# A change to a kernel

A Trainium2 kernel in raw Bass. Each change is traced through the code before it is run; then its result is given, and at the end why.

## The inputs

From the reference program:

~~~python
kernel_name = 'mk_gnn_preln_d4_gnn_r32_b6d6f2'
~~~

The reference program's inputs, by name, type and shape:

~~~text
x: float32 [3125, 128]
src: int32 [53125]
dst: int32 [53125]
edge_weight: float32 [53125]
L0_gnn_W: float32 [128, 256]
L0_gnn_b: float32 [128]
L1_gnn_W1: float32 [257, 128]
L1_gnn_b1: float32 [128]
L1_gnn_W2: float32 [128, 128]
L1_gnn_b2: float32 [128]
L1_gnn_U1: float32 [256, 128]
L1_gnn_c1: float32 [128]
L1_gnn_U2: float32 [128, 128]
L1_gnn_c2: float32 [128]
L2_gnn_W_emb: float32 [128, 128]
L2_gnn_b_emb: float32 [128]
L2_gnn_W1: float32 [128, 256]
L2_gnn_att_src1: float32 [2, 128]
L2_gnn_att_dst1: float32 [2, 128]
L2_gnn_b1: float32 [256]
L2_gnn_W2: float32 [256, 128]
L2_gnn_att_src2: float32 [1, 128]
L2_gnn_att_dst2: float32 [1, 128]
L2_gnn_b2: float32 [128]
L3_gnn_Wl1: float32 [128, 128]
L3_gnn_bl1: float32 [128]
L3_gnn_Wr1: float32 [128, 128]
L3_gnn_Wl2: float32 [128, 128]
L3_gnn_bl2: float32 [128]
L3_gnn_Wr2: float32 [128, 128]
~~~

## The kernel

This version passes the check below. Parts that the changes do not touch are left out, as marked.

~~~python
from contextlib import ExitStack
import numpy as np
import concourse.bass as bass
from concourse import mybir
N, D, E = 3125, 128, 53125
P = 125
W = N // P
EDGES = 128
TILES = -(-E // EDGES)
STEPS = TILES + W - 1
SK, SJ = 110, 4
Q = 20
QW = -(-N // Q)
NP = QW * Q
CSTEPS = TILES + QW - 1
CK, CJ = 52, 11
GCN_ROUNDS, GCN_STEPS, CNT_PER_ROUND = 44, 10, 13
TABLES = 5
GE = TABLES * EDGES
MSG_ROUNDS, MSG_SLOTS, HALF = 55, 8, 4
SUM_BANKS = (1, 2, 3, 6)
POOL_SLOTS = (1,)
GROUP = 5
GROUPS = W // GROUP
GC = GROUP * P
# ... lines 26 to 31 stand in the diff
ALU = mybir.AluOpType
ACT = mybir.ActivationFunctionType
AX = mybir.AxisListType
RMAX = bass.bass_isa.ReduceOp.max
STAGES = (("steps", SJ), ("counts", CJ),
          ("gcn_hT", GROUPS), ("gcn_aT", GROUPS), ("gcn_out", GROUPS),
          ("msg_hT", GROUPS), ("msg_P", GROUPS), ("msg_Q", GROUPS),
          ("msg_aT", GROUPS), ("msg_u", GROUPS), ("msg_out", GROUPS),
          ("gat_hT", GROUPS), ("gat_emb", GROUPS), ("gat_eT", GROUPS), ("gat_x0", GROUPS), ("gat_x1", GROUPS),
# ... lines 41 to 44 left out
def before(stage):
    n = 0
    for name, rounds in STAGES:
        if name == stage:
            return n
        n += rounds
    raise KeyError(stage)
def after(stage):
    return before(stage) + dict(STAGES)[stage]
def gnn(nc, a, out):
    ctx = ExitStack()
    with ctx:
        def sb(name, shape, dt=f32):
            return ctx.enter_context(nc.sbuf_tensor(name, shape, dt))
        sems = {}
        def sig(name):
            if name not in sems:
                sems[name] = ctx.enter_context(nc.semaphore(name))
            return sems[name]
        def dram(name, shape, dt=f32):
            return nc.dram_tensor(name, shape, dt).ap()
        win_d, cwin_d = dram("win_d", [STEPS], i32), dram("cwin_d", [CSTEPS], i32)
        dl_d, pen_d, w_d, src_d = (dram(n, [STEPS, EDGES]) for n in ("dl_d", "pen_d", "w_d", "src_d"))
# ... lines 68 to 78 stand in the diff
        K = sb("K", [128, W, NP], f16)
        U = sb("U", [128, 11100])
        ident = sb("ident", [128, 128])
        ramp = sb("ramp", [128, 128])
        keys = sb("keys", [128, W * Q], f16)
        pidx = sb("pidx", [128, 1])
        wts = sb("wts", [128, 8, D])
        bias = sb("bias", [128, 9, D])
        bcol = sb("bcol", [128, 2])
        scal = sb("scal", [128, 16])
# ... lines 89 to 92 left out
        KA = K[:, KEEP:, :].rearrange("p b d -> p (b d)").bitcast(f32)
        def carve(arena, words):
            at = [0]
            def take(*shape, dt=f32):
                size = int(np.prod(shape))
                need = size if dt in (f32, i32) else -(-size // 2)
                assert at[0] + need <= words, (at[0], need, words)
                v = arena[:, at[0]:at[0] + need]
                at[0] += need
                if dt is not f32:
                    v = v.bitcast(dt)[:, 0:size]
                if len(shape) == 2:
                    v = v.rearrange("p (a b) -> p a b", a=shape[0])
                elif len(shape) == 3:
# ... lines 107 to 109 left out
        UWORDS, KWORDS = 11100, (W - KEEP) * NP // 2
        take = carve(U, UWORDS)
# ... lines 112 to 116 left out
        KEY, SLO = take(CSTEPS, dt=f16), take(CSTEPS, dt=f16)
# ... lines 118 to 120 left out
        rows = take(TABLES, D)
        slohot = take(2, 128, dt=f16)
        cnt = take(3, W * Q, dt=f16)
        take = carve(U, UWORDS)
# ... lines 125 to 132 left out
        khot = take(2, W * Q, dt=f16)
        take = carve(rowv_all, 4 * W)
        take(2 * W)
        again, spare = take(TABLES), take(1)
# ... lines 137 to 157 left out
        take = carve(U, UWORDS)
        xw = take(W, D + 1)
        cols = take(12, W)
        AB = [take(2, GC) for _ in range(2)]
        zs = take(GROUP, GC)
        yg = take(GROUP, D)
        att = take(2, D)
        take = carve(U, UWORDS)
        take(W * (D + 1) + 12 * W + 4 * GC)
        ATT_T = take(W * D)
# ... lines 168 to 180 stand in the diff
            return pairs_of_banks[n % 2]
        KB = K[:, 0:KEEP, :].rearrange("p b d -> p (b d)").bitcast(f32)
        take = carve(KB, KEEP * NP // 2)
        X0, T0 = (take(W * D) for _ in range(2))
        H0 = HN[:, :, :].rearrange("p w d -> p (w d)")
        gathered = [sig(f"gathered{n}") for n in range(MSG_SLOTS)]
        tabled = [sig(f"tabled{n}") for n in range(TABLES)]
        block = ctx.enter_context(nc.Block())
        def wide(v):
            return v[0:P, 0:W * D].rearrange("p (w d) -> p w d", w=W)
        def over_features(v):
            return v.unsqueeze(2).to_broadcast([P, W, D])
        def over_windows(v):
            return v.unsqueeze(1).to_broadcast([P, W, D])
        @block.sync
        def _(sp):
            def loads(name, *pairs):
                for dst, src in pairs:
                    sp.dma_start(dst, src).then_inc(sig(name), 16)
            loads("x_in", (wide(X0), nodes(a["x"])))
            loads("sched_in", (tl_i[0:SK], a["last"].partition_broadcast(SK)),
                  (tl_f[3][0:SK], a["tiles"].partition_broadcast(SK)))
            loads("consts_in", (pidx[:, :], a["pidx"]), (ident[:, :], a["ident"]), (earlier, a["earlier"]),
                  (spare, a["spare"]), (keys[:, :], a["keys"]), (ramp[:, :], a["ramp"]))
            sp.wait_ge(sig("bias_zero"), 1)
            for t in range(TABLES):
                for w0 in range(0, W, 9):
                    w1 = min(w0 + 9, W)
                    loads("tables_zero", (sum_d[t][w0 * P:w1 * P].rearrange("(w p) d -> p w d", p=P), bias[0:P, 0:w1 - w0]))
# ... lines 210 to 214 left out
            sp.wait_ge(sig("h_made"), 1)
            loads("h0_out", (nodes(h0_d), wide(H0)))
# ... lines 217 to 221 left out
            def edge_rows(q, half):
                part = lambda v: v[bass.ds(q * TABLES, TABLES), :].rearrange("s e -> (s e)")
# ... lines 224 to 228 left out
            with sp.Fori(1, GCN_ROUNDS) as r:
                for half in range(2):
                    sp.wait_ge(sig("summed"), r * GCN_STEPS + half * TABLES)
# ... lines 232 to 239 left out
            sp.wait_ge(sig("summed"), STEPS + TABLES)
# ... lines 241 to 243 left out
            loads("wts_in", *[(bias[0:P, n, :], a[b].partition_broadcast(P)) for n, b in enumerate(vectors)])
            loads("wts_in", (bcol[:, 0:1], a["L1_b1"]), (bcol[:, 1:2], a["L1_c1"]))
            for t in range(TABLES):
                sp.wait_ge(tabled[t], 16 * (STEPS // TABLES + 2))
            sp.wait_ge(sig("k_out2"), 16)
            loads("nb0_in", (wide(Y), nodes(sum_d[0][0:N])))
            for t in range(1, TABLES):
# ... lines 251 to 254 left out
                loads(f"nb{t}_in", (wide((H, T)[t % 2]), nodes(sum_d[t][0:N])))
            sp.wait_ge(sig("k_out0"), 16)
            loads("x_in", (wide(X), nodes(a["x"])))
# ... lines 258 to 260 left out
            sp.wait_ge(sig("dense_copied"), after("msg_P"))
            loads("p_out", (nodes(p_d), wide(Y)))
            def message_rows(q, half):
                part = lambda v: v[bass.ds(q * HALF, HALF), :].rearrange("s e -> (s e)")
                sp.dma_start(dlb[half][0:P], part(dl_d).partition_broadcast(P)).then_inc(sig(f"rows_in{half}"), 16)
                sp.dma_start(mrhs[half][P:P + 1], part(w_d).unsqueeze(0)).then_inc(sig(f"rows_in{half}"), 16)
            def segment_rows(q, half):
                sp.dma_start(penb[half], pen_d[bass.ds(q * HALF, HALF), :].rearrange("s e -> (s e)")
# ... lines 269 to 283 left out
            loads("x_out", (nodes(x_d), wide(X)))
            for n, stage in ((5, "msg_out"), (4, "gat_emb"), (2, "gat_eT"), (0, None), (3, "gat_x1")):
                if stage:
                    sp.wait_ge(sig("dense_copied"), after(stage))
# ... lines 288 to 290 left out
            loads("xw_out", (nodes(xw1_d), wide(H)))
# ... lines 292 to 294 left out
            def store_out(sp, u, g):
                sp.wait_ge(sig("outs_free"), u * GROUPS + g + 1)
                loads("o_out", (o_d[u][g * GC:(g + 1) * GC, :].rearrange("(w p) d -> p w d", p=P), yg[0:P]))
            for u in range(3):
                if u == 1:
                    sp.wait_ge(sig("outs_ready"), GROUPS * u)
                    loads("xw_in", (xw[0:P, :, 0:D], nodes(xw1_d)))
# ... lines 302 to 305 left out
                sp.wait_ge(sig("dense_copied"), after(f"rows{u}"))
# ... lines 307 to 309 left out
                for g in range(GROUPS):
                    if g > 1:
                        sp.wait_ge(sig("min_ready"), (u * GROUPS + g - 1) * W)
                    loads(f"ab_in{g % 2}", (AB[g % 2][0:P], rows_d[u][:, g * GC:(g + 1) * GC].unsqueeze(0).to_broadcast([P, 2, GC])))
# ... lines 314 to 316 left out
                store_out(sp, u, GROUPS - 1)
                if u == 1:
                    sp.wait_ge(sig("o_out"), 16 * 2 * GROUPS)
                    loads("o_in", (wide(V1), nodes(o_d[0])))
                    sp.wait_ge(sig("dense_copied"), after("gat_o0T"))
                    loads("o_in", (wide(V1), nodes(o_d[1])))
            sp.wait_ge(sig("dense_copied"), after("gat_x2"))
            loads("wts4_in", (wts[:, 0, :], a["L3_Wr2"]))
            sp.wait_ge(sig("o_out"), 16 * 3 * GROUPS)
# ... lines 326 to 355 stand in the diff
            pool.wait_ge(sig("bias_zero"), 1)
            for t in range(TABLES):
                for half in range(2):
                    rows_ = slice(half * EDGES // 2, (half + 1) * EDGES // 2)
                    pool.dma_start(sum_d[t][N:][rows_], bias[rows_, 0, :]).then_inc(tabled[t], 16)
            def gather(dst, rows, index, sem):
                pool.indirect_dma_start(dst, None, rows, bass.IndirectOffsetOnAxis(ap=index, axis=0)).then_inc(sem, 16)
            pool.wait_ge(sig("windows_made"), 2)
            for j in range(SJ):
# ... lines 365 to 370 left out
            pool.wait_ge(sig("tables_zero"), 16 * 3 * TABLES)
            with pool.Fori(0, GCN_ROUNDS) as r:
                for half in range(2):
                    for t in range(TABLES):
                        k = r * GCN_STEPS + (half * TABLES + t)
                        pool.wait_ge(sig("rows_ready"), k + 3)
# ... lines 377 to 379 left out
                        pool.indirect_dma_start(sum_d[t], bass.IndirectOffsetOnAxis(ap=index[:, half * TABLES + t:half * TABLES + (t + 1)], axis=0),
                                                rows[:, t, :], None, compute_op=ALU.add).then_inc(tabled[t], 16)
            pool.wait_ge(sig("p_out"), 16)
            with pool.Fori(0, MSG_ROUNDS) as r:
                for half in range(2):
                    k = r * MSG_SLOTS + half * HALF
                    pool.wait_ge(sig("msg_used"), k + HALF)
                    pool.tensor_copy(index[:, half * HALF:(half + 1) * HALF], SRC[:, bass.ds(k, HALF)])\
# ... lines 388 to 392 left out
            for u in range(3):
                pool.wait_ge(sig("range_in"), u + 1)
                pool.partition_all_reduce(scal[0:P, 2:4], scal[0:P, 0:2], P, RMAX).then_inc(sig("range_out"), 1)
                for g in range(GROUPS):
                    with pool.Fori(0, GROUPS) as q:
                        for i in POOL_SLOTS:
                            pool.wait_ge(sig("exp_ready"), q * GROUP + (u * W * GROUPS + g * W + i + 1))
                            nc.gpsimd.tensor_tensor(zs[0:P, i, :], zs[0:P, i, :],
                                                    K[0:P, bass.ds(q * GROUP + i, 1), g * GC:(g + 1) * GC]
                                                    .rearrange("p a d -> p (a d)"), ALU.mult).then_inc(sig("pool_z_ready"), 1)
        @block.scalar
        def _(act):
            def copy_round(n, pairs, func=ACT.Copy, **kw):
                act.wait_ge(sig("dense_ready"), n + 1)
                for dst, src in pairs:
                    ins = nc.scalar.activation(dst, src(mm_of(n)), func, **kw)
                ins.then_inc(sig("dense_copied"), 1)
            def turned(stage, dst):
                for g in range(GROUPS):
                    copy_round(before(stage) + g,
                               [(dst[:, g * GC:(g + 1) * GC].rearrange("p (w n) -> p w n", w=GROUP), lambda mm: mm[:, 0:GROUP, 0:P])])
            def straight(stage, dst):
                for g in range(GROUPS):
                    copy_round(before(stage) + g, [(dst[0:P, g * GROUP:(g + 1) * GROUP, 0:D], lambda mm: mm[0:P, 0:GROUP, :])])
# ... lines 417 to 420 left out
            for j in range(SJ):
                copy_round(before("steps") + j, [(dst.rearrange("p (k j) -> p j k", j=SJ)[:, j, :], lambda mm, i=i: mm[:, i, 0:SK])
                                                 for i, dst in enumerate((SRC, SRCF, LAST, WT))])
            for j in range(CJ):
                copy_round(before("counts") + j, [(dst.rearrange("p (k j) -> p j k", j=CJ)[:, j, :], lambda mm, i=i: mm[:, i, 0:CK])
                                                  for i, dst in enumerate((KEY, SLO))])
            with act.Fori(0, GCN_ROUNDS) as r:
                def picked_copy(s):
                    k = r * GCN_STEPS + s
                    act.wait_ge(sig("picked_ready"), k + 3)
                    act.wait_ge(sig("summed"), k + (TABLES - 1))
                    nc.scalar.activation(picked[:, s % 2, :], PS[:, 2 + s % 2, 0:D], ACT.Copy,
                                         scale=WT[:, bass.ds(k, 1)])\
                        .then_inc(sig("picked_copied"), 1)
                def row_copy(s):
                    k = r * GCN_STEPS + s
                    act.wait_ge(sig("summed"), k + (TABLES + 1))
                    act.wait_ge(tabled[s % TABLES], r * 32 + 16 * (s // TABLES + 2))
                    nc.scalar.activation(rows[:, s % TABLES, :], PS[:, 6 + s % 2, 0:D], ACT.Copy)\
                        .then_inc(sig("rows_ready"), 1)
                for j in range(CNT_PER_ROUND):
# ... lines 442 to 444 left out
                    nc.scalar.activation(cnt[0:P, j % 3, :], PS[0:P, 4 + j % 2, 0:W * Q], ACT.Copy)\
# ... lines 446 to 451 left out
            turned("gcn_hT", HT)
            turned("gcn_aT", T)
            straight("gcn_out", wide(Y))
            roots(2)
            roots(3)
            turned("msg_hT", HT)
            straight("msg_P", wide(Y))
            act.wait_ge(sig("k_out5"), 16)
            straight("msg_Q", wide(QU))
# ... lines 461 to 463 left out
            def windows_act(r):
                return nc.values_load_multi_w_load_instructions(
                    IK[0:1, bass.ds(r * MSG_SLOTS, MSG_SLOTS)], engines=[mybir.EngineType.Activation], min_val=0, max_val=W - 1,
                    skip_runtime_bounds_check_because="steps' windows lie in this range by their construction")[1]
            def projections(window, half):
                for s in range(HALF):
                    n = half * HALF + s
                    nc.scalar.activation(Qc[0:P + 1, n, :], QU[0:P + 1].rearrange("p (w d) -> p w d", w=W)
                                         [:, bass.ds(window[n], 1), :].rearrange("p a d -> p (a d)"), ACT.Copy)\
                        .then_inc(sig("q_copied"), 1)
            def relu_half(r, half):
                act.wait_ge(sig("pre_ready"), r * 2 + (half + 1))
                act.wait_ge(sig("msg_ready"), r * 2 + (half + 1))
                nc.scalar.activation(relu, PS[:, 4, :], ACT.Relu, bias=bcol[:, 0:1]).then_inc(sig("relu_done"), 1)
            def copy_back(r, half):
                act.wait_ge(sig("back_ready"), r * 2 + (half + 2))
                act.wait_ge(sig("sums_ready"), r * MSG_SLOTS + (half * HALF + 1))
                nc.scalar.activation(back[:, :, 0:D], PS[:, 0, :].rearrange("p (s d) -> p s d", s=HALF), ACT.Copy)\
# ... lines 482 to 495 left out
            turned("msg_aT", T)
            for g in range(GROUPS):
                copy_round(before("msg_u") + g,
                           [(QU[:, g * GC:(g + 1) * GC].rearrange("p (w n) -> p w n", w=GROUP), lambda mm: mm[:, 0:GROUP, 0:P])],
                           ACT.Relu, bias=bcol[:, 1:2])
            straight("msg_out", wide(Y))
            roots(4)
            turned("gat_hT", HT)
            straight("gat_emb", wide(Y))
            turned("gat_eT", T)
            straight("gat_x0", xw)
            straight("gat_x1", wide(H))
            for u in range(3):
                copy_round(before(f"rows{u}"), [(yg[0:2 * W].rearrange("p a b -> p (a b)")[:, 0:P],
                                                 lambda mm: mm[0:2 * W, 0, 0:P])])
                def exponential(g, q, c):
                    b = q * GROUP + c
                    act.wait_ge(sig("min_ready"), q * GROUP + (u * W * GROUPS + g * W + c + 1))
                    nc.scalar.activation(zs[0:P, c, :], zs[0:P, c, :], ACT.Relu, bias=cols[0:P, 10, bass.ds(b, 1)])\
# ... lines 515 to 520 left out
                            exponential(g, q, c)
                if u == 1:
                    for n, dst in enumerate((V3, V2)):
                        act.wait_ge(sig("elu_in"), n + 1)
                        nc.scalar.activation(V2[0:P], V2[0:P], ACT.Exp).then_inc(sig("elu_out"), 1)
                        turned(f"gat_o{n}T", dst)
                    straight("gat_x2", xw)
            roots(5)
            for v in range(2):
                with act.Fori(0, GROUPS) as g:
# ... lines 531 to 543 stand in the diff
            step = sig("dve_step")
            done = [0]
            def link(ins):
                done[0] += 1
                ins.then_inc(step, 1)
                dve.wait_ge(step, done[0])
            def root(n, out):
                dve.wait_ge(sig("root_out"), n)
                if out is not None:
                    link(v_.tensor_scalar_max(rowv[:, 1, :], rowv[:, 1, :], out))
                link(v_.reciprocal(rowv[:, 1, :], rowv[:, 1, :]))
            def normalise(x, h, t, n):
                link(v_.tensor_reduce(rowv[:, 0, :], x, AX.X, ALU.add))
                link(v_.tensor_scalar_mul(rowv[:, 0, :], rowv[:, 0, :], 1.0 / D))
                link(v_.tensor_tensor(h, x, over_features(rowv[:, 0, :]), ALU.subtract))
                link(v_.tensor_tensor(t, h, h, ALU.mult))
                link(v_.tensor_reduce(rowv[:, 1, :], t, AX.X, ALU.add))
                v_.tensor_scalar(rowv[:, 1, :], rowv[:, 1, :], 1.0 / D, 1e-5, ALU.mult, ALU.add)\
                    .then_inc(sig("root_in"), 1)
                root(n, None)
                link(v_.tensor_tensor(h, h, over_features(rowv[:, 1, :]), ALU.mult))
                v_.tensor_scalar_max(h, h, 0.0).then_inc(sig("h_made"), 1)
            v_.memset(bias[:, :, :], 0.0).then_inc(sig("bias_zero"), 1)
            dve.wait_ge(sig("x_in"), 16)
            normalise(wide(X0), wide(H0), wide(T0), 1)
            def quotient(q, v, by, r, qi):
                link(v_.tensor_scalar_mul(qi, v, 1.0 / by))
                link(v_.tensor_copy(q, qi))
                link(v_.scalar_tensor_tensor(r, q, -float(by), v, ALU.mult, ALU.add))
# ... lines 573 to 578 left out
            for size, windows, sk, sj, sp_, spi in ((P, W, SK, SJ, stp, stp_i), (Q, QW, CK, CJ, ctp, ctp_i)):
                quotient(tl_f[1][0:sk], tl_f[0][0:sk], size, tl_f[2][0:sk], tl_q[0:sk])
                link(v_.scalar_tensor_tensor(tl_f[1][0:sk], tl_f[1][0:sk], float(windows - 1), tl_f[3][0:sk],
                                             ALU.min, ALU.add))
                for j in range(sj):
                    link(v_.tensor_scalar(sp_[0:sk, j, 0:1], pidx[0:sk], float(sj), float(j), ALU.mult, ALU.add))
                    link(v_.tensor_scalar(tl_f[4][0:sk], tl_f[1][0:sk], sp_[0:sk, j, 0:1], None, ALU.is_lt))
                    link(v_.tensor_reduce(sp_[0:sk, j, 1:2], tl_f[4][0:sk], AX.X, ALU.add))
                link(v_.tensor_tensor(sp_[0:sk, :, 2], sp_[0:sk, :, 0], sp_[0:sk, :, 1], ALU.subtract))
                link(v_.tensor_scalar_mul(sp_[0:sk, :, 3], sp_[0:sk, :, 2], -float(size)))
# ... lines 589 to 597 left out
            link(v_.scalar_tensor_tensor(f[1], f[0], 1.0, f[1], ALU.add, ALU.mult))
            link(v_.tensor_scalar_add(f[1], f[1], -1.0))
            link(v_.tensor_tensor(f[2], part(st_i, 1), part(st_i, 2), ALU.is_equal))
            v_.tensor_scalar(f[2], f[2], -1.0, BIG, ALU.add, ALU.mult).then_inc(sig("step_rows"), 1)
# ... lines 602 to 607 left out
            link(v_.scalar_tensor_tensor(f[3], f[2], -float(P), f[1], ALU.mult, ALU.add))
            link(v_.scalar_tensor_tensor(f[1], f[2], float(Q), f[0], ALU.mult, ALU.add))
            link(v_.tensor_single_scalar(f[2], f[0], 0.0, ALU.is_ge))
            link(v_.scalar_tensor_tensor(f[2], f[0], float(Q), f[2], ALU.is_lt, ALU.mult))
            link(v_.scalar_tensor_tensor(f[1], f[1], 1.0, f[2], ALU.add, ALU.mult))
            v_.tensor_scalar_add(f[1], f[1], -1.0).then_inc(sig("cstep_rows"), 1)
            dve.wait_ge(sig("dense_copied"), after("counts"))
# ... lines 615 to 620 left out
            def windows_of(row, at, n, last):
                return nc.values_load_multi_w_load_instructions(
                    row[0:1, bass.ds(at, n)], engines=[mybir.EngineType.DVE], min_val=0, max_val=last,
                    skip_runtime_bounds_check_because="steps' windows lie in this range by their construction")[1]
            with dve.Fori(0, GCN_ROUNDS) as r:
                dve.wait_ge(sig("tables_zero"), 16 * 3 * TABLES)
# ... lines 627 to 631 left out
                def sources(half):
                    same = src_row[half].rearrange("p (t e) -> p t e", t=TABLES)
                    v_.tensor_tensor(same, same, SRCF[:, bass.ds(r * GCN_STEPS + half * TABLES, TABLES)].unsqueeze(2)
                                     .to_broadcast([128, TABLES, EDGES]), ALU.is_equal).then_inc(sig("same_ready"), 1)
                    dve.wait_ge(sig("same_ready"), r * 2 + (half + 1))
                def earlier_ones(s):
# ... lines 638 to 640 left out
                    v_.scalar_tensor_tensor(bias[:, 1 + t, :], src_row[half][:, t * EDGES:(t + 1) * EDGES], 1.0, earlier,
                                            ALU.mult, ALU.mult, accum_out=again[:, t:t + 1]).then_inc(sig("again_made"), 1)
                def indices(half):
                    dve.wait_ge(sig("again_made"), r * GCN_STEPS + (half + 1) * TABLES)
                    v_.tensor_scalar(again, again, 0.0, spare, ALU.is_gt, ALU.mult).then_inc(sig("spare_made"), 1)
# ... lines 646 to 685 left out
            dve.wait_ge(sig("dense_copied"), after("gcn_out"))
# ... lines 687 to 694 left out
            dve.wait_ge(sig("dense_copied"), after("msg_Q"))
# ... lines 696 to 717 left out
            def add_maxima(r, half, window):
                for s in range(HALF):
# ... lines 720 to 723 left out
                    v_.tensor_tensor(part, part, PS[0:P, SUM_BANKS[s], 0:D + 1], ALU.add).then_inc(sig("sums_added"), 1)
# ... lines 725 to 744 left out
            dve.wait_ge(sig("dense_copied"), after("msg_out"))
# ... lines 746 to 749 left out
            dve.wait_ge(sig("dense_copied"), after("gat_emb"))
            v_.tensor_tensor(Y_, Y_, over_windows(bias[0:P, 3, :]), ALU.add).then_inc(sig("emb_made"), 1)
# ... lines 752 to 755 left out
            for u in range(3):
                if u == 1:
                    dve.wait_ge(sig("xw_in"), 16)
                else:
                    dve.wait_ge(sig("dense_copied"), after(("gat_x0", None, "gat_x2")[u]))
# ... lines 761 to 765 left out
                link(v_.tensor_reduce(scal[0:P, 0:1], c(0), AX.X, ALU.max))
                link(v_.tensor_reduce(scal[0:P, 1:2], c(0), AX.X, ALU.min))
                v_.tensor_scalar_mul(scal[0:P, 1:2], scal[0:P, 1:2], -1.0).then_inc(sig("range_in"), 1)
                dve.wait_ge(sig("range_out"), u + 1)
                link(v_.tensor_tensor(scal[0:P, 4:5], scal[0:P, 2:3], scal[0:P, 3:4], ALU.add))
                link(v_.tensor_scalar_max(scal[0:P, 5:6], scal[0:P, 4:5], 1e-30))
                link(v_.reciprocal(scal[0:P, 5:6], scal[0:P, 5:6]))
                link(v_.tensor_scalar(c(2), c(0), scal[0:P, 3:4], scal[0:P, 5:6], ALU.add, ALU.mult))
                link(v_.tensor_scalar_min(c(2), c(2), 1.0))
                if u == 0:
                    dve.wait_ge(sig("k_in"), 16 * 6)
                    for b in range(W):
                        part = K[0:P, b, b * P:(b + 1) * P]
                        ins = v_.tensor_tensor(part, part, ident[0:P, 0:P], ALU.add)
                    link(ins)
                v_.memset(macc_att[0:P], 0.0).then_inc(sig("max_step"), 1)
                with dve.Fori(0, W) as b:
                    dve.wait_ge(sig("max_step"), b + (u * (W + 1) + 1))
                    v_.scalar_tensor_tensor(macc_att[0:P], K[0:P, bass.ds(b, 1), 0:N].rearrange("p a d -> p (a d)"),
                                            cols[0:P, 2, bass.ds(b, 1)], macc_att[0:P], ALU.min, ALU.max)\
# ... lines 786 to 792 left out
                link(v_.tensor_scalar(c(4), c(3), scal[0:P, 4:5], scal[0:P, 3:4], ALU.mult, ALU.subtract))
                link(v_.tensor_tensor(c(5), c(4), c(1), ALU.add))
                link(v_.scalar_tensor_tensor(c(6), c(5), SLOPE, c(5), ALU.mult, ALU.max))
                v_.tensor_tensor(c(7), c(6), c(1), ALU.subtract)
                v_.tensor_scalar_mul(c(9), c(0), SLOPE - 1.0)
                link(v_.tensor_scalar_mul(c(10), c(0), -SLOPE))
                v_.scalar_tensor_tensor(c(8), c(1), -SLOPE, c(6), ALU.mult, ALU.add).then_inc(sig("ab_made"), 1)
                def minimum(g, q, i):
                    dve.wait_ge(sig("z_used"), q * GROUP + (u * W * GROUPS + g * W + i + 1))
                    v_.scalar_tensor_tensor(zs[0:P, i, :], AB[g % 2][0:P, 0, :], cols[0:P, 9, bass.ds(q * GROUP + i, 1)],
                                            AB[g % 2][0:P, 1, :], ALU.add, ALU.min).then_inc(sig("min_ready"), 1)
                def counted(g, q, i):
                    if i not in POOL_SLOTS:
                        dve.wait_ge(sig("exp_ready"), q * GROUP + (u * W * GROUPS + g * W + i + 1))
                        v_.tensor_tensor(zs[0:P, i, :], zs[0:P, i, :],
                                         K[0:P, bass.ds(q * GROUP + i, 1), g * GC:(g + 1) * GC].rearrange("p a d -> p (a d)"),
                                         ALU.mult).then_inc(sig("z_ready"), 1)
# ... lines 810 to 812 left out
                for g in range(GROUPS):
# ... lines 814 to 817 left out
                    for i in range(GROUP):
                        if i < GROUP - 2:
                            minimum(g, GROUPS - 1, i + 2)
                        elif g < GROUPS - 1:
# ... lines 822 to 828 left out
                    link(v_.tensor_scalar_add(scal[0:P, 8:13], PS[0:P, 3:8, D], 1e-16))
                    link(v_.reciprocal(scal[0:P, 8:13], scal[0:P, 8:13]))
                    for w in range(GROUP):
                        ins = v_.scalar_tensor_tensor(yg[0:P, w, :], PS[0:P, 3 + w, 0:D], scal[0:P, 8 + w:9 + w],
                                                      bias[0:P, 4 + u, :], ALU.mult, ALU.add)
                    ins.then_inc(sig("outs_free"), 1)
# ... lines 835 to 840 left out
                        link(v_.tensor_scalar_max(va, va, 0.0))
                        dve.wait_ge(sig("elu_out"), n + 1)
                        v_.scalar_tensor_tensor(va, vb, -1.0, va, ALU.add, ALU.add).then_inc(sig("elu_made"), 1)
            for b in range(W):
                part = K[0:P, b, b * P:(b + 1) * P]
                ins = v_.tensor_tensor(part, part, ident[0:P, 0:P], ALU.subtract)
            link(ins)
            dve.wait_ge(sig("x3_in"), 32)
            v_.tensor_tensor(wide(S1), wide(S1), wide(H3), ALU.add).then_inc(sig("x3_made"), 1)
# ... lines 850 to 894 stand in the diff
            def rounds(stage, ins, *ready):
                for name, value in ready:
                    pe.wait_ge(sig(name), value)
                if before(stage):
                    pe.wait_ge(sig("dense_copied"), before(stage))
                for g in range(dict(STAGES)[stage]):
                    n = before(stage) + g
                    if n > 1:
                        pe.wait_ge(sig("dense_copied"), n - 1)
                    for last in ins(g, mm_of(n)):
                        pass
                    last.then_inc(sig("dense_ready"), 1)
            def turn(src):
                def ins(g, mm):
                    for w in range(GROUP):
                        yield nc.tensor.transpose(mm[:, w, 0:P], src[0:P, g * GROUP + w, 0:D], ident[0:P, 0:P])
                return ins
            def project(*pairs):
                def ins(g, mm):
                    for w in range(GROUP):
                        at = (g * GROUP + w) * P
                        for i, (nodes_T, block_) in enumerate(pairs):
                            yield mmul(mm[0:P, w, :], nodes_T[:, at:at + P], wts[:, block_, :],
                                       start=i == 0, stop=i == len(pairs) - 1)
                return ins
            def columns(views, size):
                def ins(j, mm):
                    for i, v in enumerate(views):
                        yield nc.tensor.transpose(mm[:, i, 0:size], v[0:size, j, :], ident[0:size, 0:size])
                return ins
            pe.wait_ge(sig("consts_in"), 96)
            rounds("steps", columns((st_f[3], st_f[3], st_f[1], st_w), SK), ("step_rows", 1), ("tiles_in", 32 * SJ))
            rounds("counts", columns((ct_f[1], ct_f[3]), CK), ("cstep_rows", 1))
            pe.wait_ge(sig("h_made"), 1)
            pe.wait_ge(sig("windows_in"), 32)
            with pe.Fori(0, GCN_ROUNDS) as r:
                _, window = nc.values_load_multi_w_load_instructions(
                    IK[0:1, bass.ds(r * GCN_STEPS, GCN_STEPS)], engines=[mybir.EngineType.PE], min_val=0, max_val=W - 1,
                    skip_runtime_bounds_check_because="steps' windows lie in this range by their construction")
                def pick(s):
                    k = r * GCN_STEPS + s
                    half, t = divmod(s, TABLES)
                    pe.wait_ge(sig("dst_hot_ready"), r * 2 + (half + 1))
                    pe.wait_ge(sig("picked_copied"), k + 1)
                    mmul(PS[:, 2 + s % 2, 0:D], dst_hot[half][0:P, t * EDGES:(t + 1) * EDGES],
                         HN[0:P, bass.ds(window[s], 1), :].rearrange("p a d -> p (a d)"), start=True, stop=True)\
                        .then_inc(sig("picked_ready"), 1)
                def add_up(s):
                    k = r * GCN_STEPS + s
                    half, t = divmod(s, TABLES)
                    pe.wait_ge(sig("same_ready"), r * 2 + (half + 1))
                    pe.wait_ge(sig("picked_copied"), k + 3)
                    pe.wait_ge(sig("rows_ready"), k + 1)
                    mmul(PS[:, 6 + s % 2, 0:D], src_row[half][:, t * EDGES:(t + 1) * EDGES], picked[:, s % 2, :],
                         start=True, stop=True).then_inc(sig("summed"), 1)
                for j in range(CNT_PER_ROUND):
# ... lines 951 to 953 left out
                    mmul(PS[0:P, 4 + j % 2, 0:W * Q], slohot[:, j % 2, 0:P], khot[:, j % 2, :], start=True, stop=True)\
# ... lines 955 to 959 left out
            rounds("gcn_hT", turn(wide(H0)), ("rows_ready", STEPS + 2), ("k_out4", 16))
            rounds("gcn_aT", turn(wide(Y)), ("nb_added", TABLES - 1))
            rounds("gcn_out", project((HT, 0), (T, 1)), ("wts_in", 16 * 19))
            rounds("msg_hT", turn(wide(H)), ("h_made", 2))
            rounds("msg_P", project((HT, 2)))
            rounds("msg_Q", project((HT, 3)), ("p_out", 16))
            def first_layer(r, half):
# ... lines 967 to 969 left out
                for s in range(HALF):
                    n = half * HALF + s
                    part = PS[:, 4, s * EDGES:(s + 1) * EDGES]
                    pe.wait_ge(gathered[n], r * 16 + 16)
                    pe.wait_ge(sig("q_copied"), r * MSG_SLOTS + (n + 1))
                    mmul(part, MG[:, n, :], ident[:, :], start=True, stop=False).then_inc(sig("msg_used"), 1)
                    last = mmul(part, Qc[0:P + 1, n, :], mrhs[half][0:P + 1, s * EDGES:(s + 1) * EDGES],
                                start=False, stop=True)
                last.then_inc(sig("pre_ready"), 1)
            def second_layer(r, half):
                pe.wait_ge(sig("relu_done"), r * 2 + (half + 2))
                pe.wait_ge(sig("scan_ready"), r * 2 + (half + 1))
                mmul(PS[:, 5, :], wts[:, 4, :], relu, start=True, stop=True).then_inc(sig("msg_ready"), 1)
            def turn_back(r, half):
                pe.wait_ge(sig("scan_ready"), r * 2 + (half + 2))
                pe.wait_ge(sig("back_copied"), r * 2 + (half + 1))
                for s in range(HALF):
                    last = nc.tensor.transpose(PS[:, 0, s * EDGES:(s + 1) * EDGES], scan[:, s * EDGES:(s + 1) * EDGES],
                                               ident[:, :])
                last.then_inc(sig("back_ready"), 1)
            def pick_last(r, half):
                pe.wait_ge(sig("back_copied"), r * 2 + (half + 2))
                for s in range(HALF):
# ... lines 993 to 995 left out
                    mmul(PS[0:P, SUM_BANKS[s], 0:D + 1], lasthot[:, n, :], back[:, s, :], start=True, stop=True)\
# ... lines 997 to 1012 left out
            def hidden(g, mm):
                for w in range(GROUP):
                    at = (g * GROUP + w) * P
                    mmul(mm[:, w, 0:P], wts[:, 5, :], HT[:, at:at + P], start=True, stop=False)
                    yield mmul(mm[:, w, 0:P], wts[:, 6, :], T[:, at:at + P], start=False, stop=True)
            rounds("msg_aT", turn(wide(H)), ("agg_made", 1))
            rounds("msg_u", hidden)
            rounds("msg_out", project((QU, 7)))
            rounds("gat_hT", turn(wide(H)), ("h_made", 3))
            rounds("gat_emb", project((HT, 0)), ("wts2_in", 16 * 5))
            rounds("gat_eT", turn(wide(Y)), ("emb_made", 1))
            rounds("gat_x0", project((T, 1)))
            rounds("gat_x1", project((T, 2)))
            for u in range(3):
                pe.wait_ge(sig("max_step"), (u + 1) * (W + 1))
                for g in range(GROUPS):
                    pe.wait_ge(sig("max_reduced"), u * GROUPS + g)
                    for w in range(GROUP):
                        at = (g * GROUP + w) * P
                        last = nc.tensor.transpose(pairs_of_banks[0][0:P, w, 0:P], macc_att[0:P, at:at + P], ident[0:P, 0:P])
                    last.then_inc(sig("max_turned"), 1)
                rounds(f"rows{u}", lambda g, mm: [nc.tensor.transpose(
                    mm[0:2 * W, 0, 0:P], cols[0:P, 7:9, :].rearrange("p a w -> p (a w)"), ident[0:P, 0:P])],
                    ("ab_made", u + 1), ("max_reduced", (u + 1) * GROUPS))
                def chunk(g, b, i, first, b_round=0):
# ... lines 1038 to 1042 left out
                    rows = xw[0:P, b, :] if isinstance(b, int) else xw[0:P, bass.ds(b, 1), :].rearrange("p a d -> p (a d)")
                    for w in range(GROUP):
                        last = mmul(PS[0:P, 3 + w, 0:D + 1], zs[0:P, i, w * P:(w + 1) * P], rows,
                                    start=first, stop=False, skip_group_check=True)
                    last.then_inc(sig("z_used"), 1)
                    return last
# ... lines 1049 to 1052 left out
                        chunk(g, i, i, i == 0)
                    with pe.Fori(1, GROUPS) as q:
                        for i in range(GROUP):
                            chunk(g, q * GROUP + i, i, False, q)
                    pe.wait_ge(sig("z_used"), at + W + GROUP)
                    pe.sem_inc(sig("outs_ready"), 1)
                if u == 1:
                    for n in range(2):
                        rounds(f"gat_o{n}T", turn(V1[:, 0:W * D].rearrange("p (w d) -> p w d", w=W)), ("elu_made", n + 1))
# ... lines 1062 to 1079 stand in the diff
    from concourse.bass_utils import run_bass_kernel_spmd
    g = {k: np.asarray(v) for k, v in inputs.items()}
    pad = TILES * EDGES - E
    src, dst, w = (g[k] for k in ("src", "dst", "edge_weight"))
    s_ = np.concatenate([src, np.zeros(pad, src.dtype)]).reshape(TILES, EDGES)
    d_ = np.concatenate([dst, np.full(pad, N, dst.dtype)])
    w_ = np.concatenate([w, np.zeros(pad, w.dtype)]).reshape(TILES, EDGES)
    prev = np.concatenate([np.full(1, N + 1, dst.dtype), d_[:-1]]).reshape(TILES, EDGES)
    next_ = np.concatenate([d_[1:], np.full(1, N + 1, dst.dtype)]).reshape(TILES, EDGES)
    d_ = d_.reshape(TILES, EDGES)
    block = lambda m, i, j: m[i * D:(i + 1) * D, j * D:(j + 1) * D]
    arrays = {
        "x": g["x"], "edges": np.concatenate([s_, d_, prev, next_], 1), "ends": np.concatenate([s_, d_], 1),
        "weights": w_, "last": d_[:, -1], "tiles": np.arange(TILES, dtype=np.float32),
        "pidx": np.arange(128, dtype=np.float32).reshape(128, 1), "ident": np.eye(128, dtype=np.float32),
        "earlier": np.tril(np.ones((EDGES, EDGES), np.float32), -1), "spare": N + np.arange(128, dtype=np.float32).reshape(128, 1),
# ... lines 1096 to 1114 left out
    out = nc.dram_tensor("out", (N, D), f32, kind="ExternalOutput").ap()
# ... lines 1116 to 1118 left out
~~~

## The check

Each version is built for the chip and then run in the instruction-level simulator with its race detector on. The run must end, and the outputs must be finite and agree with the reference within bounds. A version can fail by a data race, a semaphore race, a deadlock, NaN or inf, wrong values, a read of memory that it has not written, or a refusal by the build. The simulator fills memory that was never written with NaN and refuses most reads of bytes that still belong to an earlier tile.

## Change 1, to the kernel above

~~~diff
--- before.py
+++ after.py
@@ -26,6 +26,9 @@
 KEEP = 12
 BIG = 3.0e38
 SLOPE = 0.2
+FIXED = 4096.0
+PARTS = (2, 3)
+assert FIXED * D**0.5 < 65504 and W <= 2 * 13
 assert SK * SJ == STEPS == GCN_ROUNDS * GCN_STEPS == MSG_ROUNDS * MSG_SLOTS
 assert CK * CJ == CSTEPS == GCN_ROUNDS * CNT_PER_ROUND and W * Q <= 512 and GCN_STEPS == 2 * TABLES
 f32, i32, f16, bf16 = mybir.dt.float32, mybir.dt.int32, mybir.dt.float16, mybir.dt.bfloat16
@@ -68,11 +71,9 @@
         sum_d = [dram(f"sum{n}_d", [N + EDGES, D]) for n in range(TABLES)]
         x_d = dram("x_d", [N, D])
         h0_d, p_d = dram("h0_d", [N, D]), dram("p_d", [N, D])
-        h3_d, g3_d = dram("h3_d", [N, D]), dram("g3_d", [N, D])
         xw1_d = dram("xw1_d", [N, D])
         o_d = [dram(f"o{n}_d", [N, D]) for n in range(3)]
         rows_d = [dram(f"rows{n}_d", [2, N]) for n in range(3)]
-        agg_d = [dram(f"agg{n}_d", [N, D]) for n in range(2)]
         k_d = dram("k_d", [P, (W - KEEP) * NP // 2])
         def nodes(ap):
             return ap.rearrange("(w p) d -> p w d", p=P)
@@ -168,13 +169,20 @@
         macc_att = ATT_T[:, 0:N]
         take = carve(U, UWORDS)
         V1, V2, V3 = take(W * (D + 1)), take(W * D), take(N)
-        hs1 = U[:, 0:W * (3 * D + 2) // 2].bitcast(bf16).rearrange("p (w c) -> p w c", w=W)
-        hs2 = U[:, UWORDS - W * (3 * D + 2) // 2:UWORDS].bitcast(bf16).rearrange("p (w c) -> p w c", w=W)
-        S1, S2 = U[:, 0:W * D], U[:, W * D:2 * W * D]
-        S3 = U[:, 2 * W * D:2 * W * D + N]
-        H3 = U[:, UWORDS - W * D:UWORDS]
-        sg0 = U[:, 5000:5000 + GROUP * D].rearrange("p (w d) -> p w d", w=GROUP)
-        sg1 = U[:, 0:GROUP * D].rearrange("p (w d) -> p w d", w=GROUP)
+        hs1 = U[:, 0:W * (2 * D + 2) // 2].bitcast(f16).rearrange("p (w c) -> p w c", w=W)
+        hs2 = U[:, 0:W * (3 * D + 2) // 2].bitcast(bf16).rearrange("p (w c) -> p w c", w=W)
+        S1, S2, H3 = U[:, 0:W * D], U[:, W * (D + 1):W * (2 * D + 1)], U[:, UWORDS - W * D:]
+        agg1 = S2.rearrange("p (w d) -> p w d", w=W)
+        agg2 = U[:, W * (3 * D + 2) // 2:][:, 0:(GROUP - 1) * GROUPS * D].rearrange("p (w d) -> p w d", d=D)
+        rest = U[:, W * (3 * D + 2) // 2:][:, 0:13 * D].rearrange("p (w d) -> p w d", d=D)
+        def mean_of(v, g, w):
+            if v == 0:
+                where = agg1, g * GROUP + w
+            elif w < GROUP - 1:
+                where = agg2, g * (GROUP - 1) + w
+            else:
+                where = bias, g
+            return where[0][0:P, bass.ds(where[1], 1), :].rearrange("p a d -> p (a d)")
         PS = ctx.enter_context(nc.psum_tensor("PS", [128, 8, 512], f32))
         pairs_of_banks = [PS[:, n:n + 2, :].rearrange("p b (j c) -> p (b j) c", c=128) for n in (0, 6)]
         def mm_of(n):
@@ -326,30 +334,16 @@
             loads("x3_in", (wide(S1), nodes(x_d)), (wide(H3), nodes(o_d[2])))
             sp.wait_ge(sig("x3_made"), 1)
             loads("x3_out", (nodes(x_d), wide(S1)))
-            sp.wait_ge(sig("h_made"), 4)
-            loads("h3_out", (nodes(h3_d), wide(H3)))
-            for v in range(2):
-                for g in range(GROUPS):
-                    sp.wait_ge(sig("sg_ready"), GROUP * (v * GROUPS + g + 2))
-                    loads("agg_out", (agg_d[v][g * GC:(g + 1) * GC, :].rearrange("(w p) d -> p w d", p=P),
-                                      (sg0, sg1)[v][0:P]))
-                sp.wait_ge(sig("agg_out"), 16 * GROUPS * (v + 1) + 1)
-                loads("s_in", (wide(S1), nodes(agg_d[v])))
-                sp.wait_ge(sig("dense_copied"), after(f"sage{v + 1}_aT"))
-                loads("s_in", (wide(S1), nodes((h3_d, g3_d)[v])))
-                if v == 0:
-                    sp.wait_ge(sig("g3_made"), 1)
-                    loads("g3_out", (nodes(g3_d), wide(S1)))
             sp.wait_ge(sig("dense_copied"), after("sage2_out"))
-            loads("x4_in", (wide(S2), nodes(x_d)))
+            loads("x4_in", (wide(S1), nodes(x_d)))
             sp.wait_ge(sig("x4_made"), 1)
-            loads("stored", (nodes(out), wide(S1)))
+            loads("stored", (nodes(out), wide(H3)))
             sp.wait_ge(sig("stored"), 16)
         @block.gpsimd
         def _(pool):
             for name, free in (("msg_used", MSG_SLOTS), ("sums_added", HALF),
                                ("csum_ready", 2), ("cnt_copied", 2), ("cnt_added", 2), ("z_used", GROUP), ("sg_ready", GROUP),
-                               ("picked_ready", 2), ("picked_copied", 2), ("summed", TABLES), ("rows_ready", 2), ("agg_out", 1),
+                               ("picked_ready", 2), ("picked_copied", 2), ("summed", TABLES), ("rows_ready", 2),
                                ("relu_done", 1), ("msg_ready", 1), ("scan_ready", 1), ("back_ready", 1),
                                ("back_copied", 1), ("carried", 1), ("index_ready", 1), ("sums_ready", 1)):
                 pool.sem_inc(sig(name), free)
@@ -531,13 +525,11 @@
                     for w in range(GROUP):
                         i = g * GROUP + (v * W + w)
                         act.wait_ge(sig("sage_ready"), i + 1)
-                        if w == 0:
-                            act.wait_ge(sig("agg_out"), g * 16 + (v * GROUPS * 16 + 1))
-                        nc.scalar.activation((sg0, sg1)[v][0:P, w, :], PS[0:P, 3 + w, 2 * D:3 * D], ACT.Copy)\
-                            .then_inc(sig("third_copied"), 1)
-                turned(f"sage{v + 1}_aT", S2)
-                turned(f"sage{v + 1}_hT", S3)
-                straight(f"sage{v + 1}_out", wide(S1))
+                        nc.scalar.activation(mean_of(v, g, w), PS[0:P, 3 + w, (PARTS[v] - 1) * D:PARTS[v] * D], ACT.Copy)\
+                            .then_inc(sig("last_copied"), 1)
+                turned(f"sage{v + 1}_aT", S1)
+                turned(f"sage{v + 1}_hT", S2)
+                straight(f"sage{v + 1}_out", wide(H3))
         @block.vector
         def _(dve):
             v_ = nc.vector
@@ -850,45 +842,57 @@
             dve.wait_ge(sig("x3_made"), 1)
             normalise(wide(S1), wide(H3), wide(S2), 5)
             dve.wait_ge(sig("x3_out"), 16)
-            dve.wait_ge(sig("h3_out"), 16)
-            def split(src, parts):
-                link(v_.tensor_copy(parts[0:P, :, 0:D], src))
-                for n in range(1, 3):
-                    link(v_.tensor_tensor(src, src, parts[0:P, :, (n - 1) * D:n * D], ALU.subtract))
-                    link(v_.tensor_copy(parts[0:P, :, n * D:(n + 1) * D], src))
-                v_.memset(parts[0:P, :, 3 * D:3 * D + 2], 1.0).then_inc(sig("parts_made"), 1)
-            split(wide(H3), hs1)
+            h_, t_ = wide(H3), wide(S2)
+            dve.wait_ge(sig("h_made"), 4)
+            link(v_.tensor_scalar_mul(t_, h_, FIXED))
+            link(v_.tensor_copy(hs1[0:P, :, 0:D], t_))
+            link(v_.tensor_tensor(t_, t_, hs1[0:P, :, 0:D], ALU.subtract))
+            v_.memset(hs1[0:P, :, 2 * D:2 * D + 2], 1.0)
+            v_.tensor_copy(hs1[0:P, :, D:2 * D], t_).then_inc(sig("parts_made"), 1)
+            def split(src):
+                v_.memset(hs2[0:P, :, 3 * D:3 * D + 2], 1.0)
+                for w0, w1 in ((0, 13), (13, W)):
+                    parts, left = hs2[0:P, w0:w1], rest[0:P, 0:w1 - w0]
+                    link(v_.tensor_copy(parts[:, :, 0:D], src[:, w0:w1]))
+                    link(v_.tensor_tensor(left, src[:, w0:w1], parts[:, :, 0:D], ALU.subtract))
+                    link(v_.tensor_copy(parts[:, :, D:2 * D], left))
+                    link(v_.tensor_tensor(left, left, parts[:, :, D:2 * D], ALU.subtract))
+                    ins = v_.tensor_copy(parts[:, :, 2 * D:3 * D], left)
+                    if w0 == 0:
+                        link(ins)
+                ins.then_inc(sig("parts_made"), 1)
             for v in range(2):
                 with dve.Fori(0, GROUPS) as g:
                     n = 0
                     base = done[0]
                     for w in range(GROUP):
                         i = g * GROUP + (v * W + w)
-                        dst, bank = (sg0, sg1)[v][0:P, w, :], PS[0:P, 3 + w, :]
+                        dst, bank = mean_of(v, g, w), PS[0:P, 3 + w, :]
                         def chained(ins):
                             nonlocal n
                             n += 1
                             ins.then_inc(step, 1)
                             dve.wait_ge(step, g * (4 * GROUP) + (base + n))
-                        dve.wait_ge(sig("third_copied"), i + 1)
-                        chained(v_.tensor_scalar_max(scal[0:P, 13:14], bank[:, 3 * D:3 * D + 1], 1.0))
+                        dve.wait_ge(sig("last_copied"), i + 1)
+                        chained(v_.tensor_scalar_max(scal[0:P, 13:14], bank[:, PARTS[v] * D:PARTS[v] * D + 1], 1.0))
                         chained(v_.reciprocal(scal[0:P, 14:15], scal[0:P, 13:14]))
+                        if v == 0:
+                            chained(v_.tensor_scalar_mul(scal[0:P, 14:15], scal[0:P, 14:15], 1.0 / FIXED))
                         chained(v_.tensor_scalar(dst, dst, scal[0:P, 14:15], None, ALU.mult))
-                        chained(v_.scalar_tensor_tensor(dst, bank[:, D:2 * D], scal[0:P, 14:15], dst, ALU.mult, ALU.add))
+                        if v == 1:
+                            chained(v_.scalar_tensor_tensor(dst, bank[:, D:2 * D], scal[0:P, 14:15], dst, ALU.mult, ALU.add))
                         v_.scalar_tensor_tensor(dst, bank[:, 0:D], scal[0:P, 14:15], dst, ALU.mult, ALU.add)\
                             .then_inc(sig("sg_ready"), 1)
                         dve.wait_ge(sig("sg_ready"), i + (GROUP + 1))
                 done[0] += 4 * GROUP * GROUPS
                 dve.wait_ge(sig("dense_copied"), after(f"sage{v + 1}_out"))
-                link(v_.tensor_tensor(wide(S1), wide(S1), over_windows(bias[0:P, 7 + v, :]), ALU.add))
+                link(v_.tensor_tensor(wide(H3), wide(H3), over_windows(bias[0:P, 7 + v, :]), ALU.add))
                 if v == 0:
-                    v_.tensor_scalar_max(wide(S1), wide(S1), 0.0).then_inc(sig("g3_made"), 1)
-                    dve.wait_ge(sig("g3_out"), 16)
-                    split(wide(S1), hs2)
+                    link(v_.tensor_scalar_max(wide(H3), wide(H3), 0.0))
+                    split(wide(H3))
                 else:
-                    link(v_.tensor_scalar_max(wide(S1), wide(S1), 0.0))
                     dve.wait_ge(sig("x4_in"), 16)
-                    v_.tensor_tensor(wide(S1), wide(S1), wide(S2), ALU.add).then_inc(sig("x4_made"), 1)
+                    v_.scalar_tensor_tensor(wide(H3), wide(H3), 0.0, wide(S1), ALU.max, ALU.add).then_inc(sig("x4_made"), 1)
         @block.tensor
         def _(pe):
             mmul = nc.tensor.matmul
@@ -1062,18 +1066,21 @@
                     rounds("gat_x2", project((V3, 3), (V2, 4)))
             for v in range(2):
                 pe.wait_ge(sig("parts_made"), v + 1)
-                hs = (hs1, hs2)[v]
+                hs, size = (hs1, hs2)[v], PARTS[v] * D + 1
                 with pe.Fori(0, GROUPS) as g:
                     for w in range(GROUP):
                         pe.wait_ge(sig("sg_ready"), g * GROUP + (v * W + w + 1))
                         for b in range(W):
-                            last = mmul(PS[0:P, 3 + w, 0:3 * D + 1], K[0:P, b, bass.ds(g * GC + w * P, P)],
-                                        hs[0:P, b, 0:3 * D + 1], start=b == 0, stop=b == W - 1)
+                            last = mmul(PS[0:P, 3 + w, 0:size], K[0:P, b, bass.ds(g * GC + w * P, P)],
+                                        hs[0:P, b, 0:size], start=b == 0, stop=b == W - 1)
                         last.then_inc(sig("sage_ready"), 1)
                 name = f"sage{v + 1}"
-                rounds(f"{name}_aT", turn(wide(S1)), ("s_in", 16 * (2 * v + 1)))
-                rounds(f"{name}_hT", turn(wide(S1)), ("s_in", 16 * (2 * v + 2)))
-                rounds(f"{name}_out", project((S2, 5 if v == 0 else 7), (S3, 6 if v == 0 else 0)),
+                def means_turned(g, mm, v=v):
+                    for w in range(GROUP):
+                        yield nc.tensor.transpose(mm[:, w, 0:P], mean_of(v, g, w), ident[0:P, 0:P])
+                rounds(f"{name}_aT", means_turned, ("sg_ready", (v + 1) * W + GROUP))
+                rounds(f"{name}_hT", turn(wide(H3)))
+                rounds(f"{name}_out", project((S1, 5 if v == 0 else 7), (S2, 6 if v == 0 else 0)),
                        ("wts3_in", 48), ("wts4_in", 16))
 def kernel(**inputs):
     import concourse.bacc as bacc
~~~

### Trace

1. The diff in order.
- Constants FIXED, PARTS and an assert.
- DRAM h3_d, g3_d and agg_d removed.
- Views in U: hs1 becomes f16 with two parts, hs2 moves to word 0, S2 moves by 25 words, S3/sg0/sg1 go. agg1, agg2, rest and `mean_of` are new.
- sync: stores and reloads through agg, h3 and g3 removed. x4_in goes to S1, the output leaves from H3.
- gpsimd: no initial increment of agg_out.
- scalar: last part copied to `mean_of`, signal last_copied. Turned copies go to S1 and S2, output to H3.
- vector: new splits, scaling by FIXED, chained counts, final fused op.
- tensor: sizes 257 and 385, aT reads `mean_of`, hT reads H3, waits changed.

2. Word ranges in U (W=25, D=128). hs1 = 25*258/2 = 3225, so [0,3225). hs2 = 25*386/2 = 4825, so [0,4825). S1 = [0,3200). S2 and agg1 = [3225,6425), 3200 words. agg2 = 4825 + 4*5*128 = [4825,7385). rest = 4825 + 1664 = [4825,6489). H3 = [7900,11100). Nothing meets H3, and the turned copies need only 3125 words. `bass.ds(where[1], 1)` reaches agg1 blocks 0..24, agg2 0..19 and bias 0..4, all in bounds.

3. Is the shifted S2 free when normalise 5 writes it? The new words 6400..6424 belonged to zs ([6025,9150)). The x3_in loads follow `o_out` at 16*3*GROUPS, so every output group was produced, and normalise follows x3_in at 32. Matmuls and Pool multiplies on zs lie behind that chain.

4. First split. `wait_ge(sig("x3_out"), 16)` protects S1, which hs1 overwrites. `h_made` at 4 is the fourth normalise (others feed waits 1, 2 and 3), so h_ has landed. Multiply to t_, copy to hs1, subtract in place are each linked. The low copy follows the linked subtraction. hs1 ends where t_ begins. The ones memset has no increment, but the last copy follows it on the same engine. Does parts_made cover it? ScalarE, VectorE and GpSimd queues are strict FIFO per the Trainium skill's PSUM page, and memset and copy both run on the datapath; the later copy's completion lies behind the memset's. The same page's warning about sequencer nops does not arise, since the increment sits on an engine instruction.

5. Values of the f16 parts. A normalised row is at most sqrt(128)=11.31; times 4096 is about 46341, below 65504. The residual is at most 16. Two f16 parts carry about 22 bits. K is f16 as well, and the sum is fp32 in PSUM. Column 256 of hs1 is 1.0, so the degree is in `bank[:, PARTS[v] * D]` = column 256 for v=0 and 384 for v=1. Size 257 and 385 both fit 512 columns of one bank.

6. Arithmetic of the mean. v=0: ACT copies columns 128:256 (low part), DVE multiplies by 1/(degree*4096), then adds columns 0:128 times the same scalar. v=1: ACT copies 256:384, then D:2D, then 0:D are added without FIXED. Both sums are complete. The division by FIXED enters only the scalar, so the degree's max with 1.0 is taken before it, as needed.

7. Chained counts. v=0: max, reciprocal, scale, multiply = 4. v=1: max, reciprocal, multiply, first addition = 4. `g * (4 * GROUP) + (base + n)` reaches base+20 after trip 0, base+100 after trip 4, and `done[0] += 4 * GROUP * GROUPS` adds 100. Matches.

8. Semaphore trips. sg_ready starts at 5. v=0,g=0,w=0: PE waits 1, signals sage_ready 1; ACT copies, last_copied 1; DVE finishes at sg_ready 6 and waits 0+6. g=1,w=0: PE waits 6, so bank 3 is free of both readers. v=0 last, i=24: sg_ready 30. v=1,g=0,w=0: PE waits 26, met; parts_made 2 is the stronger gate. v=1 last: 55. DVE reads a bank only after last_copied i+1, so ACT and DVE do not share a bank at once.

9. The rounds use banks 0,1 and 6,7; the means occupy 3..7. Can aT hit bank 6 or 7 during a read? It waits `("sg_ready", (v + 1) * W + GROUP)` = 30 or 55, after every DVE read. That wait also makes every mean visible before the transposes, replacing the removed s_in and agg_out waits. For v=1 the matmuls follow parts_made 2, itself after `dense_copied` of sage1_out.

10. Overwrites in v=0. aT copies go to [0,3125), over hs1, whose matmuls finished before sg_ready 30; agg1 starts at 3225. hT copies overwrite agg1: `rounds` for hT first waits dense_copied of `before(stage)`, so all aT transposes were finished. hT reads H3, written before parts_made; the linked split there used t_, leaving H3 whole. The output goes to H3 after the hT rounds.

11. Second split. DVE waits for sage1_out, so S1 and S2 reads are over before hs2 and rest are written. Bias addition and max are linked. Chunks are 13 and 12 windows; left is rewritten in the second chunk, and `if w0 == 0: link(ins)` closes its last reader. The final copy carries parts_made. The source H3 is not changed, so hT in v=1 reads the right rows.

12. v=1 means: agg2 starts at 4825 exactly where hs2 ends, and rest's last reader is before parts_made. Does bias lose anything needed? Slots 0..4 are overwritten; attention used 4..6 earlier, and only 8 is read afterwards by `bias[0:P, 7 + v, :]`. In v=1 the aT copies in [0,3125) miss agg2; the hT copies overlap it, but only after all aT transposes.

13. Ending. x4_in lands in S1 after sage2_out, whose matmuls were the last S1 readers. x_d was stored by x3_out, which DVE awaited before this whole chain. `scalar_tensor_tensor(H3, 0.0, S1, max, add)` gives relu plus residual after the linked bias addition and x4_in; the store of H3 waits x4_made.

14. Operands: weights remain S1 (mean) with 5/7 and S2 (h) with 6/0, the old pairing. The ACT and DVE destinations are SBUF with runtime offsets like other `bass.ds` views. PE calls `mean_of` with plain integers, a static slice; nothing printed shows a refusal. STAGES rows for sage are left out.

15. No fault was found. The riskiest access is the means living in agg1 and in agg2 plus bias beside the split arrays while S1 and S2 are refilled; the wait on sg_ready 30 or 55 and the dense_copied wait at the start of hT close it. The forecast is a pass, with slight doubt for the unseen lines.

Verdict before the run: it passes the check (chance of passing: 88 in 100).

### Result

The version passed the check.

## Why change 1 passed

A near version failed with a data race:

~~~text
RaceCondition: Single-core race (core 0)
READ(U) without proper synchronization with prior op WRITE(U) which is DVE instruction #4857, but this READ is only synchronized with DVE instructions through #4856.
Prior Instruction I-6421 : DVE TensorScalarPtr wait:S[dve_step]>=203 out=[dt.float32@U_set+7900:[[11100, 125], [1, 3200]]] in=[dt.float32@U_set+7900:[[11100, 125], [1, 3200]], 0] op0=AluOpType.max reverse0=False op1=AluOpType.bypass reverse1=False apply_transpose=False is_tensor_scalar_addr=False is_scalar_tensor_tensor=False is_tensor_tensor_scan=False negate_second_output=False  update:S[h_made]++1
[cut]
~~~

From that version to this one:

~~~diff
--- before.py
+++ after.py
@@ -844,4 +844,5 @@
             dve.wait_ge(sig("x3_out"), 16)
             h_, t_ = wide(H3), wide(S2)
+            dve.wait_ge(sig("h_made"), 4)
             link(v_.tensor_scalar_mul(t_, h_, FIXED))
             link(v_.tensor_copy(hs1[0:P, :, 0:D], t_))
~~~

The easiest place to break was the first read of H3. The last op of `normalise` is `v_.tensor_scalar_max(h, h, 0.0)`, and it increments `h_made`, not `dve_step`. So no `link` waits for that write before the next read of H3. Before the change the order came indirectly: the sync queue waited for `h_made` at 4, stored H3 with `h3_out`, and the vector engine waited for `h3_out`. The change removes both the store and that wait. What remains, `dve.wait_ge(sig("x3_out"), 16)`, only concerns the earlier store of S1.

The added `dve.wait_ge(sig("h_made"), 4)` restores the order directly; the three earlier `normalise` calls bring the count to 3.

The near version lacks only that line. Its message names the write: max over `U_set+7900`, 3200 words, `update:S[h_made]++1`, DVE #4857, with the reader synchronized only through #4856. The reader is cut off; likely it is `link(v_.tensor_scalar_mul(t_, h_, FIXED))`, the next read of H3. The deciding rule, that program order on one engine does not order a read after a write, comes from the message. The Trainium skill's VectorE page agrees: its DRAIN does not make a same-engine read-after-write safe. The accepted run shows nothing about the chip.

The trace in hindsight. The forecast was right. Step 4 decided it: it names `h_made` at 4 as the fourth normalise, "so h_ has landed". It does not say that the removed `h3_out` wait did this job before. Step 15 puts the riskiest access elsewhere, in the means beside the split arrays; the near run shows that the H3 read was a real risk too.

Step 12's "rest's last reader is before parts_made" holds: that reader is the final copy of the second chunk, and `parts_made` is its own increment, which comes when the copy completes.

Step 4's inference from FIFO queues to the memset's completion went beyond the page's words; the simulator accepts it. Steps 9 and 14 lean on the partly unprinted STAGES; the pass settles that doubt for the simulator.

To carry over. When a change removes a store and the wait on it, list which earlier writes that wait ordered, and check that another wait that covers them, or an explicit drain, replaces it, even when writer and reader share the vector engine.
